# A change to a kernel

A Trainium2 kernel in raw Bass. Each change is traced through the code before it is run; then its result is given, and at the end why.

## The inputs

From the reference program:

~~~python
kernel_name = 'mk_xattn_ffn_d1_seqx_r2_7bd3d2'
~~~

The reference program's inputs, by name, type and shape:

~~~text
x: float32 [4, 1024, 1024]
ctx_2048: float32 [4, 1024, 1024]
mask_BxS2_ik0: int32 [4, 1024]
L0_xattn_Wq: float32 [1024, 1024]
L0_xattn_bq: float32 [1024]
L0_xattn_Wk: float32 [1024, 1024]
L0_xattn_bk: float32 [1024]
L0_xattn_Wv: float32 [1024, 1024]
L0_xattn_bv: float32 [1024]
L0_xattn_Wo: float32 [1024, 1024]
L0_xattn_bo: float32 [1024]
L0_xattn_ln_gamma: float32 [1024]
L0_xattn_ln_beta: float32 [1024]
L0_xattn_residual_scale: float32 []
L0_ffn_gate_weight: float32 [64, 1024]
L0_ffn_w_gate: float32 [64, 1024, 384]
L0_ffn_w_up: float32 [64, 1024, 384]
L0_ffn_w_down: float32 [64, 384, 1024]
~~~

## The kernel

This version passes the check below. Parts that the changes do not touch are left out, as marked.

~~~python
from contextlib import ExitStack
import math
import numpy as np
import concourse.bass as bass
from concourse import mybir
F32, F32R = mybir.dt.float32, mybir.dt.float32r
I32, U32 = mybir.dt.int32, mybir.dt.uint32
ALU, ACT, AX = mybir.AluOpType, mybir.ActivationFunctionType, mybir.AxisListType
P = 128
HD = 64
HALF = 512
TOPK = 8
W = 32
G = P // W
# ... lines 15 to 19 left out
class Scope:
# ... lines 21 to 23 left out
    def sb(self, name, shape, dt=F32):
        return self.stack.enter_context(self.nc.sbuf_tensor(f"{self.name}_{name}", shape, dt))
    def ps(self, name, shape, dt=F32):
        return self.stack.enter_context(self.nc.psum_tensor(f"{self.name}_ps_{name}", shape, dt))
    def sem(self, name):
        self.sems.append(self.nc.alloc_semaphore(f"{self.name}_{name}"))
        return self.sems[-1]
# ... lines 31 to 33 left out
def f32(ap):
    return ap.bitcast(F32)
def grouped(rows, s):
    n = rows.shape[1] // G
    return rows[:, s * n:(s + 1) * n, :].rearrange("o (j a) i -> a (o j) i", a=W)
def in_chunks(rows):
    return rows.rearrange("p (j s a) -> p j s a", s=G, a=W)
def by_quarter(rows):
# ... lines 42 to 53 stand in the diff
    STORES = (4, 1, 4)
    with ExitStack() as st:
        s = Scope(nc, st, "proj")
        w_raw = s.sb("w_raw", [P, PIECES, CP, HALF])
        w_hi, w_lo = s.sb("w_hi", [P, C, H], F32R), s.sb("w_lo", [P, C, H], F32R)
        a_raw = s.sb("a_raw", [P, C, HALF])
# ... lines 60 to 82 stand in the diff
        def blocks(eng, body):
            for p in (K, V, Q):
                body(p, 0, 0)
                with eng.Fori(0, NB // 2 - 1) as i:
                    body(p, i, 1)
                    body(p, i + 1, 0)
                body(p, NB // 2 - 1, 1)
        def is_first(t2, b):
            return known(t2) and b == 0
        def is_last(t2, b):
            return known(t2) and b == 1
        def following(p, t2, b):
            if is_last(t2, b):
                return (p + 1, 0, 0) if p < Q else None
            return (p, t2 + b, 1 - b)
# ... lines 98 to 104 stand in the diff
            m = piece(p, half, k)
            if m >= PIECES:
                eng.wait_ge(w_lo_done, m - PIECES + 1)
            rows = weights[p][k * CP * P:(k + 1) * CP * P, half * HALF:(half + 1) * HALF]
# ... lines 109 to 122 stand in the diff
            return slice(half * HALF, (half + 1) * HALF)
        with nc.Block() as block:
            @block.gpsimd
# ... lines 126 to 140 stand in the diff
                    load_weights(pool, K, 1, k)
                def body(p, t2, b):
                    after = following(p, t2, b)
                    if after is None:
# ... lines 145 to 151 stand in the diff
                            load_weights(pool, p + 1, 0, k)
                    if p < Q and is_last(t2, b):
                        for k in range(PIECES):
                            load_weights(pool, p + 1, 1, k)
                blocks(pool, body)
            @block.sync
            def _(sp):
                for k in range(PIECES):
                    load_weights(sp, K, 0, k)
                def load_x(j, jb):
                    sp.dma_start(xin[:, jb], x[bass.ds(j * P, P), :]).then_inc(x_in[jb], 16)
                load_x(0, 0)
# ... lines 164 to 170 stand in the diff
                        sp.dma_start(vst[bass.ds((2 * t2 + b) * HALF + r * P, P), h0:h0 + HALF // HD, :],
                                     f32(vo[:, q]).rearrange("p h two d -> p h (two d)")).then_inc(stored[q], 16)
                        return
                    cols = columns(b)
                    for hh in range(2):
                        bh = t2 * NH + 2 * g + hh
                        for k, tile in enumerate((o_hi, o_lo)):
                            if p == K:
                                dst = kst[bass.ds(bh, 1), k * HD:(k + 1) * HD, cols]
                            else:
# ... lines 181 to 202 stand in the diff
                    m = piece(p, half, k)
                    if m < PIECES:
                        act.wait_ge(w_first_in[k], 16)
                    else:
                        act.wait_ge(w_in[k], 16 * (m // PIECES))
# ... lines 208 to 221 stand in the diff
                    nc.scalar.activation(o_hi[:, q], acc[:, g % BANKS], ACT.Identity,
                                         bias=(bias_k if p == K else bias_q)[:, g:g + 1]).then_inc(o_hi_done, 1)
# ... lines 224 to 234 stand in the diff
                act.wait_ge(bias_in, 48)
                act.wait_ge(eps_ready, 1)
                def body(p, t2, b):
                    after = following(p, t2, b)
# ... lines 239 to 245 stand in the diff
                        if after and g < PIECES:
                            high(*after, g)
                        if is_last(t2, b) and after and g in (3, 4):
                            weights_high(p + 1, 0, 2 * (g - 3))
# ... lines 250 to 258 stand in the diff
                def weights_low(p, half, k):
                    dve.wait_ge(w_hi_done, piece(p, half, k) + 1)
                    where = (slice(None), chunks(k), columns(half))
# ... lines 262 to 271 stand in the diff
                        dve.wait_ge(o_hi_done, n + 1)
                        nc.vector.tensor_tensor(vo[:, q, :, 1], v32[:, q].rearrange("p (h d) -> p h d", d=HD),
                                                f32(vo[:, q, :, 0]), ALU.subtract).then_inc(o_lo_done, 1)
                        return
                    dve.wait_ge(o_hi_done, n + 1)
                    nc.vector.scalar_tensor_tensor(
                        out=o_lo[:, q], in0=acc[:, g % BANKS], scalar=(bias_k if p == K else bias_q)[:, g:g + 1], in1=f32(o_hi[:, q]),
                        op0=ALU.add, op1=ALU.subtract).then_inc(o_lo_done, 1)
                def layernorm(t2, b, g):
                    j, jb = norm_tile(t2, b, g), g // 2 % 2
                    dve.wait_ge(x_in[jb], 16 * (LN // 2 * (2 * t2 + b) + g // 4 + 1))
                    for h in range(HV):
                        nc.vector.bn_stats(stats[:, jb, h], xin[:, jb, columns(h)]).then_inc(stats_done, 1)
                    dve.wait_ge(stats_done, HV * (j + 1))
                    dve.sem_inc(dve_passed, 1)
                    nc.vector.bn_aggr(mv[:, jb], stats[:, jb]).then_inc(mv_done, 1)
                    dve.wait_ge(std_done, j + 1)
# ... lines 289 to 296 stand in the diff
                    low(K, 0, 0, k)
                    weights_low(K, 0, k)
                dve.wait_ge(bias_in, 48)
                def body(p, t2, b):
                    after = following(p, t2, b)
# ... lines 302 to 308 stand in the diff
                        if after and g < PIECES:
                            low(*after, g)
                        if is_last(t2, b) and after and g in (3, 4):
                            weights_low(p + 1, 0, 2 * (g - 3))
                            weights_low(p + 1, 0, 2 * (g - 3) + 1)
                        if p == K and g % 2 == 0:
                            layernorm(t2, b, g)
                blocks(dve, body)
            @block.tensor
# ... lines 318 to 326 stand in the diff
                                pe.wait_ge(a_lo_done, n * PIECES + c // CP + 1)
                            if is_first(t2, b) and r == 0 and c % CP == 0:
                                pe.wait_ge(w_lo_done, piece(p, half, c // CP) + 1)
                            if p == V:
                                hi, lo = (a[:, b, c, r * P:(r + 1) * P] for a in (a_hi, a_lo))
                                mhi, mlo = (w[:, c, columns(half)] for w in (w_hi, w_lo))
                            else:
                                hi, lo = (w[:, c, g * P:(g + 1) * P] for w in (w_hi, w_lo))
                                mhi, mlo = a_hi[:, b, c], a_lo[:, b, c]
                            o_ = acc[:, g % BANKS]
                            nc.tensor.matmul(o_, hi, mhi, start=(c == 0), stop=False)
# ... lines 338 to 353 stand in the diff
    NH, C, HV = NHB // B, S // P, S // HALF
    NPAIR = NHB // 2
    with ExitStack() as st:
# ... lines 357 to 363 left out
        H = NH * HD
# ... lines 365 to 376 left out
        stored = [s.sem(f"stored{i}") for i in range(2)]
        w_in, w_hi_done, w_lo_done = s.sem("w_in"), s.sem("w_hi_done"), s.sem("w_lo_done")
        sums_in, inverted, inverses_stored, first_in = s.sem("sums_in"), s.sem("inverted"), s.sem("inverses_stored"), s.sem("first_in")
        ctx_v = ctxst.rearrange("(c p) t -> p c t", p=P)
# ... lines 381 to 387 left out
        with nc.Block() as block:
            @block.sync
            def _(sp):
                sp.dma_start(m_int[:], mask).then_inc(mask_in, 16)
                def load_scores(i, bt, b):
                    bh = bt * NH + 2 * i + b
                    sp.dma_start(f32(kt[:, b]), kst[bass.ds(bh, 1)].rearrange("o p t -> (o p) t")).then_inc(kq_in[b], 16)
# ... lines 395 to 398 left out
                def load_values(i, bt, b):
                    for k in range(2):
                        src = vst_v[bt, :, :, bass.ds(2 * i + b, 1), k * HD:(k + 1) * HD]
# ... lines 402 to 431 left out
                for b in range(2):
                    sp.dma_start(x_t[:, b], x[b * P:(b + 1) * P, :]).then_inc(first_in, 16)
                    sp.dma_start(c_raw[:, b], ctx_v[:, :, b * P:(b + 1) * P]).then_inc(first_in, 16)
                    for k in range(2):
                        src = rsums[b].rearrange("(c k) n -> k c n", k=2)[k].partition_broadcast(HD)
# ... lines 437 to 464 left out
            def _(pe):
                def scores(pair, u):
# ... lines 467 to 472 left out
                    for h in range(HV):
                        cols = slice(h * HALF, (h + 1) * HALF)
                        nc.tensor.matmul(sc[:, u % 2, cols], kt[:, b, c * P:(c + 1) * P], qh[:, b, cols], start=True, stop=False)
                        last = nc.tensor.matmul(sc[:, u % 2, cols], kt[:, b, c * P:(c + 1) * P], ql[:, b, cols], start=False, stop=True)
                    last.then_inc(scores_done, 1)
                def values(pair, u, first):
# ... lines 479 to 484 left out
                    for h in range(HV):
# ... lines 486 to 488 left out
                        last = nc.tensor.matmul(o[:, b, cols], stationary(b, c, 1), p_hi[:, u % 2, cols], start=False, stop=(c == C - 1))
# ... lines 490 to 529 left out
            def _(dve):
# ... lines 531 to 543 left out
                for b in range(2):
                    z = (1 - b) * HD
                    nc.vector.memset(f32(v[:, b, :, z:z + HD]), float(np.float32(1.0 + 1e-8)))
                    last = nc.vector.memset(f32(v[:, b, :, z + 2 * HD:z + 3 * HD]), 0.0)
# ... lines 548 to 588 left out
def output_pass(nc, ctxst, sums, rsums, w_hi, w_lo, c_raw, r_t, x_t, bo, gamma, beta, rscale, x, gateT, acc, h2st, table, dir_sb, raw_first, w_first):
    H, T = ctxst.shape
    C, NT, E, HV = H // P, T // P, gateT.shape[1], H // HALF
    NCOL = 3
    n_at, base_at, last_at, row_at = directory(E)
    with ExitStack() as st:
# ... lines 595 to 605 left out
        rs_raw, rs_sb, eps = s.sb("rs_raw", [P, 1]), s.sb("rs", [P, 1]), s.sb("eps", [P, 1])
        ident, ones, before = s.sb("ident", [P, P]), s.sb("ones", [P, P]), s.sb("before", [P, P])
        ones_rows = s.sb("ones_rows", [P, P], F32R)
        stats, mv, std, rstd = s.sb("stats", [P, 2, HV, 6]), s.sb("mv", [P, 2, 2]), s.sb("std", [P, 2, 1]), s.sb("rstd", [P, 2, 1])
# ... lines 610 to 614 left out
        row_e, record = s.sb("row_e", [P, E]), s.sb("record", [P, 2, TOPK, 2])
        fill, zeros = s.sb("fill", [P, P, 2]), s.sb("zeros", [P, P])
        tile_id, cmp, started = s.sb("tile_id", [P, NCOL]), s.sb("cmp", [P, NCOL, E]), s.sb("started", [P, NCOL])
        first_of, row_f, row_i = s.sb("first_of", [P, NCOL]), s.sb("row_f", [P, NCOL]), s.sb("row_i", [P, NCOL], I32)
        cnt, tiles_i, tiles_f, upto, base = s.sb("cnt", [P, E]), s.sb("tiles_i", [P, E], I32), s.sb("tiles_f", [P, E]), s.sb("upto", [P, E]), s.sb("base", [P, E])
        o = s.ps("o", [P, 2, H])
        tps, lps, pps = s.ps("tps", [P, C, P]), s.ps("lps", [P, HALF]), s.ps("pps", [P, HALF])
        sums_in, inverted, inverses_stored = s.sem("sums_in"), s.sem("inverted"), s.sem("inverses_stored")
        c_in, x_in = [s.sem(f"c_in{i}") for i in range(2)], [s.sem(f"x_in{i}") for i in range(2)]
# ... lines 624 to 628 left out
        t_done, h2T_done, logits_done, diff_done, e8_done = s.sem("t_done"), s.sem("h2T_done"), s.sem("logits_done"), s.sem("diff_done"), s.sem("e8_done")
        route_step, mask_done, record_done, pos_done, slot_step, slot_done = s.sem("route_step"), s.sem("mask_done"), s.sem("record_done"), s.sem("pos_done"), s.sem("slot_step"), s.sem("slot_done")
        stored, scattered = [s.sem(f"stored{i}") for i in range(2)], [s.sem(f"scattered{i}") for i in range(2)]
# ... lines 632 to 635 left out
        ctx_v = ctxst.rearrange("(c p) t -> p c t", p=P)
# ... lines 637 to 640 left out
        def known(v):
            return isinstance(v, int)
# ... lines 643 to 656 left out
        with nc.Block() as block:
# ... lines 658 to 664 left out
                def load_x(i, b):
                    sp.dma_start(x_t[:, b], x[bass.ds(i * P, P), :]).then_inc(x_in[b], 16)
# ... lines 667 to 750 left out
            def _(pe):
# ... lines 752 to 766 left out
                def transpose(j, b):
                    pe.wait_ge(h2_done, j + 1)
                    for c in range(C):
                        last = nc.tensor.transpose(tps[:, c], h2[:, b, c * P:(c + 1) * P], ident[:])
                    last.then_inc(t_done, 1)
                def logits_of(j):
# ... lines 773 to 777 left out
                    for c in range(C):
                        last = nc.tensor.matmul(lps[:, 0:E], h2T[:, c], gate_sb[:, c], start=(c == 0), stop=(c == C - 1))
# ... lines 780 to 983 left out
def experts_pass(nc, h2st, hst, table, dir_sb, raw_first, w_gate, w_up, w_down, acc):
    E, H, I = w_gate.shape
    C, CI, HV = H // P, I // P, H // HALF
    n_at, base_at, last_at, row_at = directory(E)
    NDIR = dir_sb.shape[1]
    MAX_TILES = NDIR - row_at - 1
    with ExitStack() as st:
        s = Scope(nc, st, "moe")
        raw_g, raw_u = raw_first
        raw_d = s.sb("raw_d", [P, CI, H])
        gu_hi, gu_lo = s.sb("gu_hi", [P, 2, 2, C, I], F32R), s.sb("gu_lo", [P, 2, 2, C, I], F32R)
# ... lines 995 to 999 left out
        rec_g, rec_w, rec_s = s.sb("rec_g", [P, G, 2]), s.sb("rec_w", [P, 2]), s.sb("rec_s", [P, 2])
        group, rows = s.sb("group", [P, 1]), s.sb("rows", [P, G], I32)
        hidden_g = s.sb("hidden_g", [P, G, I // G])
        gate_ps, up_ps, hT_ps = s.ps("gate", [P, HALF]), s.ps("up", [P, HALF]), s.ps("hT", [P, G * P])
        turned, y_ps = s.ps("turned", [P, H]), s.ps("y", [P, H])
# ... lines 1005 to 1010 left out
        raw_in = [s.sem(f"raw_in{i}") for i in range(3)]
        ready, zeroed, pool_passed, sp_passed = s.sem("ready"), s.sem("zeroed"), s.sem("pool_passed"), s.sem("sp_passed")
        rows_done, turned_done, hidden_stored, hidden_in = s.sem("rows_done"), s.sem("turned_done"), s.sem("hidden_stored"), s.sem("hidden_in")
        act_passed = s.sem("act_passed")
        w_hi_done, w_lo_done = s.sem("w_hi_done"), s.sem("w_lo_done")
        rec_g_in, rec_w_in, rec_s_in, gathered, added = s.sem("rec_g_in"), s.sem("rec_w_in"), s.sem("rec_s_in"), s.sem("gathered"), s.sem("added")
        xT_hi_done, xT_lo_done = s.sem("xT_hi_done"), s.sem("xT_lo_done")
# ... lines 1018 to 1031 stand in the diff
                body(1, 1, True, True)
            with eng.Fori(1 if peel else 0, E // 2 - 1) as h:
                body(2 * h, 0, True, True)
                body(2 * h + 1, 1, True, True)
            body(E - 2, 0, True, False)
            body(E - 1, 1, False, False)
        def expert_tiles(eng, e, first_tile, tile):
            n = eng.value_load(dir_sb[0:1, bass.ds(n_at + e, 1)], min_val=1, max_val=REGION // P)
            base = eng.value_load(dir_sb[0:1, bass.ds(base_at + e, 1)], min_val=0, max_val=MAX_TILES - 64)
            first_tile(base)
            with eng.If(n > 1):
                with eng.Fori(1, n) as j:
                    tile(base + j)
        with nc.Block() as block:
            @block.sync
            def _(sp):
                def record_groups(rows):
                    for k in range(G):
                        sp.dma_start(rec_g[k * W:(k + 1) * W], rows.rearrange("(g b) w -> b g w", b=W)).then_inc(rec_g_in, 16)
                record_groups(table[REGION:REGION + P, :])
                sp.dma_start(rec_w[:], table[REGION:REGION + P, :]).then_inc(rec_w_in, 16)
                for loaded in raw_in[:2]:
                    sp.sem_inc(loaded, 16)
                sp.sem_inc(hidden_stored, 16)
                sp.sem_inc(hidden_in, 16 * G)
                for k in range(G):
                    sp.dma_start(raw_d[k * W:(k + 1) * W], grouped(w_down[0:1], k)).then_inc(raw_in[2], 16)
                last_tile = sp.value_load(dir_sb[0:1, last_at:last_at + 1], min_val=E - 1, max_val=MAX_TILES - 2)
# ... lines 1060 to 1062 left out
                def record(dst, t, sem):
                    sp.dma_start(dst[:], record_rows(t)).then_inc(sem, 16)
                for t in range(3):
                    sp.wait_ge(rows_done, t + 1)
                    record_groups(record_rows(t + 1))
                def tile(t, is_first=False):
                    sp.wait_ge(hidden_done, t + 2)
                    sp.wait_ge(hidden_in, 16 * G * (t + 1))
# ... lines 1071 to 1086 stand in the diff
                def expert(e, b, has_next, has_second):
                    expert_tiles(sp, e, lambda t: tile(t, isinstance(e, int) and e == 0), tile)
                experts(sp, expert, peel=True)
                sp.wait_ge(added, 16 * last_tile + 16)
                record(rec_s, last_tile, rec_s_in)
                sp.wait_ge(rec_w_in, 16 * last_tile + 32)
                sp.sem_inc(sp_passed, 1)
                sp.wait_ge(rec_g_in, 16 * G * last_tile + 5 * 16 * G)
                sp.sem_inc(sp_passed, 1)
                sp.wait_ge(gathered, 16 * G * last_tile + 4 * 16 * G)
                sp.sem_inc(sp_passed, 1)
                sp.wait_ge(added, 16 * last_tile + 32)
                sp.sem_inc(sp_passed, 1)
            @block.gpsimd
            def _(pool):
                last_tile = pool.value_load(dir_sb[0:1, last_at:last_at + 1], min_val=E - 1, max_val=MAX_TILES - 2)
                def gather(t):
                    pool.wait_ge(rec_g_in, 16 * G * (t + 1))
                    pool.wait_ge(turned_done, t)
                    pool.sem_inc(pool_passed, 1)
                    nc.gpsimd.tensor_scalar(rows[:], rec_g[:].bitcast(I32)[:, :, 0], float(G), group[:], ALU.mult, ALU.add).then_inc(rows_done, 1)
                    pool.wait_ge(rows_done, t + 1)
                    pool.sem_inc(pool_passed, 1)
                    for g in range(G):
                        nc.gpsimd.indirect_dma_start(
                            out=tokens[:, g * (H // G):(g + 1) * (H // G)], out_offset=None, in_=h2_quarters,
                            in_offset=bass.IndirectOffsetOnAxis(ap=rows[:, g:g + 1], axis=0)).then_inc(gathered, 16)
                def add(t):
                    pool.wait_ge(rec_s_in, 16 * (t + 2))
                    pool.sem_inc(pool_passed, 1)
                    pool.wait_ge(y_done, t + 3)
                    pool.sem_inc(pool_passed, 1)
                    nc.gpsimd.indirect_dma_start(
                        out=acc[:, :], out_offset=bass.IndirectOffsetOnAxis(ap=rec_s[:].bitcast(I32)[:, 0:1], axis=0),
                        in_=y[:], in_offset=None, compute_op=ALU.add).then_inc(added, 16)
                pool.wait_ge(ready, G)
                gather(0)
                nc.gpsimd.memset(f32(d_lo[:, 1]), 0.0).then_inc(zeroed, 1)
# ... lines 1125 to 1132 stand in the diff
                def down(t, b):
                    pe.wait_ge(hT_lo_done, t + 2)
                    pe.wait_ge(y_done, t + 2)
                    for h in range(HV):
                        cols = slice(h * HALF, (h + 1) * HALF)
                        for c in range(CI):
                            nc.tensor.matmul(y_ps[:, cols], hT_hi[:, c], d_hi[:, b, c, cols], start=(c == 0), stop=False)
                            nc.tensor.matmul(y_ps[:, cols], hT_hi[:, c], d_lo[:, b, c, cols], start=False, stop=False)
                            last = nc.tensor.matmul(y_ps[:, cols], hT_lo[:, c], d_hi[:, b, c, cols], start=False, stop=(c == CI - 1))
                    last.then_inc(down_done, 1)
                def tile(t, b, b_before, e=None):
                    pe.wait_ge(xT_lo_done, t + 1)
# ... lines 1145 to 1152 stand in the diff
                        last.then_inc(gu_done, 1)
                    down(t - 1, b_before)
                    if e is not None:
                        pe.wait_ge(w_lo_done, PIECES * e + PIECES)
                pe.wait_ge(zeroed, 3)
                def expert(e, b, has_next, has_second):
# ... lines 1159 to 1164 stand in the diff
                def split(e, b, lo, hi):
                    for n, (raw, loaded, high, low) in enumerate(pieces(b)):
                        if lo <= n < hi:
                            act.wait_ge(loaded, (16 * G if loaded is raw_in[2] else 16) * (e + 1))
                            nc.scalar.copy(high, raw).then_inc(w_hi_done, 1)
                def tokens_high(t):
                    act.wait_ge(turned_done, t + 1)
                    if not (isinstance(t, int) and t == 0):
                        act.wait_ge(gu_done, 2 * t)
                    nc.scalar.copy(by_group(xT_hi), xT_ps).then_inc(xT_hi_done, 1)
                def output(t, is_first=False):
                    act.wait_ge(down_done, t + 2)
# ... lines 1177 to 1215 stand in the diff
                last_tile = act.value_load(dir_sb[0:1, last_at:last_at + 1], min_val=E - 1, max_val=MAX_TILES - 2)
                output(last_tile)
            @block.vector
            def _(dve):
                def split(e, b, lo, hi):
                    for n, (raw, loaded, high, low) in enumerate(pieces(b)):
                        if lo <= n < hi:
                            dve.wait_ge(w_hi_done, PIECES * e + n + 1)
                            nc.vector.tensor_tensor(low, raw, f32(high), ALU.subtract).then_inc(w_lo_done, 1)
# ... lines 1225 to 1227 left out
                def turn_tokens(t):
# ... lines 1229 to 1231 left out
                    nc.vector.transpose(turned[:], tokens[:]).then_inc(turned_done, 1)
# ... lines 1233 to 1236 left out
                def tile(t, e=None, b=None):
                    dve.wait_ge(silu_done, t + 1)
                    dve.wait_ge(gu_done, 2 * t + 2)
                    dve.wait_ge(hidden_stored, 16 * (t + 1))
                    dve.wait_ge(rec_w_in, 16 * (t + 1))
# ... lines 1242 to 1255 stand in the diff
                for k in range(G):
                    nc.vector.memset(group[k * W:(k + 1) * W], float(k)).then_inc(ready, 1)
# ... lines 1258 to 1267 stand in the diff
                        expert_tiles(dve, e, lambda t: tile(t, e + 1, 1 - b), tile)
                        split(e + 1, 1 - b, GU, PIECES)
                    else:
                        expert_tiles(dve, e, tile, tile)
                experts(dve, expert)
def cross_attention_and_experts(nc, x, ctxT, mask, wqT, bq, wkT, bk, wvT, bv, woT, bo, gamma, beta, rscale,
                                gateT, w_gate, w_up, w_down, out):
    H, T = ctxT.shape
    B, E = mask.shape[1], w_gate.shape[0]
# ... lines 1277 to 1288 stand in the diff
        raw_first = [raw[:, k * (H // P) * I:(k + 1) * (H // P) * I].rearrange("p (c i) -> p c i", i=I) for k in range(2)]
        dir_sb = first.sb("dir", [1, directory(E)[-1] + 1 + 3 * P], I32)
        with ExitStack() as st:
            ahead = Scope(nc, st, "ahead")
# ... lines 1293 to 1298 left out
def kernel(**inputs):
# ... lines 1300 to 1303 left out
    B, S, H = x.shape
    T = B * S
    def transposed(name):
        return given[name].reshape(-1, H).T
# ... lines 1308 to 1333 left out
~~~

## The check

Each version is built for the chip and then run in the instruction-level simulator with its race detector on. The run must end, and the outputs must be finite and agree with the reference within bounds. A version can fail by a data race, a semaphore race, a deadlock, NaN or inf, wrong values, a read of memory that it has not written, or a refusal by the build. The simulator fills memory that was never written with NaN and refuses most reads of bytes that still belong to an earlier tile.

## Change 1, to the kernel above

~~~diff
--- before.py
+++ after.py
@@ -42,12 +42,13 @@
     return rows.rearrange("p (s j a) -> p j s a", s=G, a=W)
 def row_broadcast(dram_row, n):
     return dram_row.broadcast_to([P, n])
-def projections_pass(nc, ctxT, x, wkT, wvT, wqT, bk, bv, bq, xnT, kst, vst, qst):
+def projections_pass(nc, ctxT, x, wkT, wvT, wqT, bk, bv, bq, xnst, kst, vst, qst):
     H, T = ctxT.shape
     C = H // P
     NB = T // HALF
     NH = H // HD
-    G, BANKS, PIECES, LN = C, 4, 4, HALF // P
+    ROUNDS, BANKS, PIECES, LN = C, 4, 4, HALF // P
+    GROUPS = HALF // W
     CP = C // PIECES
     HV = H // HALF
     K, V, Q = range(3)
@@ -60,23 +61,24 @@
         a_hi, a_lo = s.sb("a_hi", [P, 2, C, HALF], F32R), s.sb("a_lo", [P, 2, C, HALF], F32R)
         o, v32 = s.sb("o", [P, 2, 2 * HALF], F32R), s.sb("v32", [P, 2, HALF])
         bias_k, bias_q, bias_v = s.sb("bias_k", [P, C]), s.sb("bias_q", [P, C]), s.sb("bias_v", [P, H])
-        xin, xn, xT = s.sb("xin", [P, 2, H]), s.sb("xn", [P, 2, H]), s.sb("xT", [P, 2, C, P])
+        rows = s.sb("rows", [P, 4, H])
+        xin, xn = rows[:, 0:2], rows[:, 2:4]
+        xg = rows[:].rearrange("p q n -> p (q n)").rearrange("p (g n) -> p g n", g=GROUPS)
         stats, mv = s.sb("stats", [P, 2, HV, 6]), s.sb("mv", [P, 2, 2])
-        std, rstd, eps, ident = s.sb("std", [P, 2, 1]), s.sb("rstd", [P, 2, 1]), s.sb("eps", [P, 1]), s.sb("ident", [P, P])
-        acc, tps = s.ps("acc", [P, BANKS, HALF]), s.ps("tps", [P, 2, C, P])
+        std, rstd, eps = s.sb("std", [P, 2, 1]), s.sb("rstd", [P, 2, 1]), s.sb("eps", [P, 1])
+        acc = s.ps("acc", [P, BANKS, HALF])
         o_hi, o_lo = o[:, :, 0:HALF], o[:, :, HALF:2 * HALF]
         vo = o[:].rearrange("p q (h two d) -> p q h two d", two=2, d=HD)
         w_first_in, w_in, a_in = [s.sem(f"w_first_in{k}") for k in range(PIECES)], [s.sem(f"w_in{k}") for k in range(PIECES)], [s.sem(f"a_in{k}") for k in range(PIECES)]
-        x_in, xT_stored = [s.sem(f"x_in{b}") for b in range(2)], [s.sem(f"xT_stored{b}") for b in range(2)]
-        bias_in, eps_ready, zeroed, ident_ready = s.sem("bias_in"), s.sem("eps_ready"), s.sem("zeroed"), s.sem("ident_ready")
+        x_in, xn_stored = [s.sem(f"x_in{b}") for b in range(2)], [s.sem(f"xn_stored{b}") for b in range(2)]
+        bias_in, eps_ready, xg_in = s.sem("bias_in"), s.sem("eps_ready"), s.sem("xg_in")
         w_hi_done, w_lo_done, a_hi_done, a_lo_done = s.sem("w_hi_done"), s.sem("w_lo_done"), s.sem("a_hi_done"), s.sem("a_lo_done")
         stats_done, mv_done, std_done, rstd_done = s.sem("stats_done"), s.sem("mv_done"), s.sem("std_done"), s.sem("rstd_done")
-        xn_done, t_done, xT_done = s.sem("xn_done"), s.sem("t_done"), s.sem("xT_done")
+        xn_done, turned_done = s.sem("xn_done"), s.sem("turned_done")
         product_done, v32_done, o_hi_done, o_lo_done = s.sem("product_done"), s.sem("v32_done"), s.sem("o_hi_done"), s.sem("o_lo_done")
         stored = [s.sem(f"stored{q}") for q in range(2)]
         dve_passed, sp_passed = s.sem("dve_passed"), s.sem("sp_passed")
-        sources = [src.rearrange("(c p) t -> p c t", p=P) for src in (ctxT, ctxT, xnT)]
-        xnT_v = sources[Q]
+        ctx_v = ctxT.rearrange("(c p) t -> p c t", p=P)
         weights = (wkT, wvT, wqT)
         def known(v):
             return isinstance(v, int)
@@ -98,7 +100,7 @@
         def number(p, t2, b):
             return p * NB + 2 * t2 + b
         def stores_before(p, t2, b, g):
-            return 16 * (sum(STORES[i] * NB * G // 2 for i in range(p)) + STORES[p] * ((2 * t2 + b) * (G // 2) + g // 2))
+            return 16 * (sum(STORES[i] * NB * ROUNDS // 2 for i in range(p)) + STORES[p] * ((2 * t2 + b) * (ROUNDS // 2) + g // 2))
         def piece(p, half, k):
             return (2 * p + half) * PIECES + k
         def load_weights(eng, p, half, k):
@@ -109,14 +111,16 @@
             eng.dma_start(w_raw[:, k], rows.rearrange("(c p) n -> p c n", p=P)).then_inc(w_in[k] if m >= PIECES else w_first_in[k], 16)
         def norm_tile(t2, b, g):
             return LN * (2 * t2 + b) + g // 2 if g % 2 == 0 else None
-        def transposed_tile(p, t2, b, g):
-            if g % 2 == 0 or p == Q or p == V and not (is_first(t2, b) and g == 1) or p == K and is_first(t2, b) and g == 1:
-                return None
-            if p == V:
-                return LN * NB - 1
-            return LN * (2 * t2 + b) + (g - 3) // 2
-        def stored_tiles(p, t2, b, g):
-            return LN // 2 * (NB if p == V else 2 * t2 + b) + (g - 3) // 2 // 2
+        def turned(p, k):
+            raw = a_raw[:, chunks(k)]
+            if p < Q:
+                return raw
+            return raw.rearrange("p c t -> p (c t)").rearrange("p (g c b) -> p c g b", g=GROUPS, b=W)
+        def split(p, tile, b, k):
+            piece = tile[:, b, chunks(k)]
+            if p < Q:
+                return piece
+            return piece.rearrange("p c (g b) -> p c g b", b=W)
         def chunks(k):
             return slice(k * CP, (k + 1) * CP)
         def columns(half):
@@ -126,15 +130,18 @@
             def _(pool):
                 def load(p, t2, b):
                     n, t = number(p, t2, b), 2 * t2 + b
+                    if p == Q:
+                        if not is_first(t2, b):
+                            pool.wait_ge(turned_done, PIECES * t)
+                        for k in range(P // W):
+                            part = xnst[bass.ds(t * HALF, HALF), k * (H * W // P):(k + 1) * (H * W // P)]
+                            pool.dma_start(xg[k * W:(k + 1) * W], part.rearrange("(g b) n -> b g n", b=W)).then_inc(xg_in, 16)
+                        return
                     for k in range(PIECES):
                         if not (known(n) and n == 0):
                             pool.wait_ge(a_lo_done, (n - 1) * PIECES + k + 1)
-                        pool.dma_start(a_raw[:, chunks(k)], sources[p][:, chunks(k), bass.ds(t * HALF, HALF)]).then_inc(a_in[k], 16)
+                        pool.dma_start(a_raw[:, chunks(k)], ctx_v[:, chunks(k), bass.ds(t * HALF, HALF)]).then_inc(a_in[k], 16)
                 load(K, 0, 0)
-                nc.gpsimd.memset(ident[:], 0.0).then_inc(zeroed, 1)
-                pool.wait_ge(zeroed, 1)
-                nc.gpsimd.affine_select(out=ident[:], in_=ident[:], compare_op=ALU.not_equal, fill=1.0, base=0,
-                                        pattern=[[-1, P]], channel_multiplier=1).then_inc(ident_ready, 1)
                 for dst, src in ((bias_k, bk), (bias_q, bq), (bias_v, row_broadcast(bv, H))):
                     pool.dma_start(dst[:], src).then_inc(bias_in, 16)
                 for k in range(PIECES):
@@ -145,7 +152,7 @@
                         return
                     if p == V and is_last(t2, b):
                         for j in range(2):
-                            pool.wait_ge(xT_stored[j], 16 * LN * NB // 2)
+                            pool.wait_ge(xn_stored[j], 16 * LN * NB // 2)
                     load(*after)
                     if p < Q and is_first(t2, b):
                         for k in range(PIECES):
@@ -164,7 +171,7 @@
                 load_x(1, 1)
                 def store(p, t2, b, g):
                     n, q = number(p, t2, b), g % 2
-                    sp.wait_ge(o_lo_done, n * G + g + 1)
+                    sp.wait_ge(o_lo_done, n * ROUNDS + g + 1)
                     if p == V:
                         half, r = g // LN, g % LN
                         h0 = half * (HALF // HD)
@@ -181,22 +188,18 @@
                                 dst = qst[bass.ds(bh, 1), k, :, cols]
                             sp.dma_start(dst.rearrange("o d t -> (o d) t"), f32(tile[hh * HD:(hh + 1) * HD, q])).then_inc(stored[q], 16)
                 def body(p, t2, b):
-                    for g in range(G):
+                    for g in range(ROUNDS):
                         store(p, t2, b, g)
-                        if p == K and g % 2 == 0 and not (is_last(t2, b) and g // 2 + 2 >= LN):
-                            j = norm_tile(t2, b, g)
+                        if p == K and g % 2 == 0:
+                            j, jb = norm_tile(t2, b, g), g // 2 % 2
                             sp.wait_ge(xn_done, j + 1)
                             sp.sem_inc(sp_passed, 1)
-                            load_x(j + 2, g // 2 % 2)
-                        j = transposed_tile(p, t2, b, g)
-                        if j is not None:
-                            jb = (g - 3) // 2 % 2
-                            sp.wait_ge(xT_done, j + 1)
-                            sp.sem_inc(sp_passed, 1)
-                            sp.dma_start(xnT_v[:, :, bass.ds(j * P, P)], xT[:, jb]).then_inc(xT_stored[jb], 16)
+                            sp.dma_start(xnst[bass.ds(j * P, P), :], xn[:, jb]).then_inc(xn_stored[jb], 16)
+                            if not (is_last(t2, b) and g // 2 + 2 >= LN):
+                                load_x(j + 2, jb)
                 blocks(sp, body)
                 for q in range(2):
-                    sp.wait_ge(stored[q], 16 * sum(STORES) * NB * G // 2)
+                    sp.wait_ge(stored[q], 16 * sum(STORES) * NB * ROUNDS // 2)
             @block.scalar
             def _(act):
                 def weights_high(p, half, k):
@@ -208,14 +211,17 @@
                     nc.scalar.copy(w_hi[:, chunks(k), columns(half)], w_raw[:, k]).then_inc(w_hi_done, 1)
                 def high(p, t2, b, k):
                     n = number(p, t2, b)
-                    act.wait_ge(a_in[k], 16 * (n + 1))
-                    nc.scalar.copy(a_hi[:, b, chunks(k)], a_raw[:, chunks(k)]).then_inc(a_hi_done, 1)
+                    if p < Q:
+                        act.wait_ge(a_in[k], 16 * (n + 1))
+                    else:
+                        act.wait_ge(turned_done, (2 * t2 + b) * PIECES + k + 1)
+                    nc.scalar.copy(split(p, a_hi, b, k), turned(p, k)).then_inc(a_hi_done, 1)
                 def evacuate(p, t2, b, g):
-                    n, q = number(p, t2, b) * G + g, g % 2
+                    n, q = number(p, t2, b) * ROUNDS + g, g % 2
                     if not (p == K and is_first(t2, b) and g < 2):
                         act.wait_ge(stored[q], stores_before(p, t2, b, g))
                     if p == V:
-                        act.wait_ge(v32_done, (2 * t2 + b) * G + g + 1)
+                        act.wait_ge(v32_done, (2 * t2 + b) * ROUNDS + g + 1)
                         nc.scalar.copy(vo[:, q, :, 0], v32[:, q].rearrange("p (h d) -> p h d", d=HD)).then_inc(o_hi_done, 1)
                         return
                     act.wait_ge(product_done, n + 1)
@@ -224,11 +230,6 @@
                 def root(j, jb):
                     act.wait_ge(mv_done, j + 1)
                     nc.scalar.activation(std[:, jb], mv[:, jb, 1:2], ACT.Sqrt, bias=eps[:]).then_inc(std_done, 1)
-                def transposed(j, jb, tiles_before):
-                    act.wait_ge(t_done, j + 1)
-                    if not (known(tiles_before) and tiles_before == 0):
-                        act.wait_ge(xT_stored[jb], 16 * tiles_before)
-                    nc.scalar.copy(xT[:, jb], tps[:, jb]).then_inc(xT_done, 1)
                 for k in range(PIECES):
                     high(K, 0, 0, k)
                     weights_high(K, 0, k)
@@ -239,7 +240,7 @@
                     if is_first(t2, b):
                         weights_high(p, 1, 0)
                         weights_high(p, 1, 1)
-                    for g in range(G):
+                    for g in range(ROUNDS):
                         evacuate(p, t2, b, g)
                         if is_first(t2, b) and g < 2:
                             weights_high(p, 1, 2 + g)
@@ -250,9 +251,6 @@
                             weights_high(p + 1, 0, 2 * (g - 3) + 1)
                         if p == K and g % 2 == 0:
                             root(norm_tile(t2, b, g), g // 2 % 2)
-                        j = transposed_tile(p, t2, b, g)
-                        if j is not None:
-                            transposed(j, (g - 3) // 2 % 2, stored_tiles(p, t2, b, g))
                 blocks(act, body)
             @block.vector
             def _(dve):
@@ -262,10 +260,16 @@
                     nc.vector.tensor_tensor(w_lo[where], w_raw[:, k], f32(w_hi[where]), ALU.subtract).then_inc(w_lo_done, 1)
                 def low(p, t2, b, k):
                     dve.wait_ge(a_hi_done, number(p, t2, b) * PIECES + k + 1)
-                    nc.vector.tensor_tensor(a_lo[:, b, chunks(k)], a_raw[:, chunks(k)], f32(a_hi[:, b, chunks(k)]),
+                    nc.vector.tensor_tensor(split(p, a_lo, b, k), turned(p, k), f32(split(p, a_hi, b, k)),
                                             ALU.subtract).then_inc(a_lo_done, 1)
+                def turn(p, t2, b, k):
+                    n = number(p, t2, b)
+                    dve.wait_ge(xg_in, 16 * (P // W) * (2 * t2 + b + 1))
+                    dve.wait_ge(a_lo_done, (n - 1) * PIECES + k + 1)
+                    columns_of_piece = slice(k * CP * W, (k + 1) * CP * W)
+                    nc.vector.transpose(a_raw[:, chunks(k)].rearrange("p c t -> p (c t)"), xg[:, :, columns_of_piece]).then_inc(turned_done, 1)
                 def evacuate(p, t2, b, g):
-                    n, q = number(p, t2, b) * G + g, g % 2
+                    n, q = number(p, t2, b) * ROUNDS + g, g % 2
                     if p == V:
                         dve.wait_ge(product_done, n + 1)
                         nc.vector.tensor_tensor(v32[:, q], acc[:, g % BANKS], bias_v[:, columns(g // LN)], ALU.add).then_inc(v32_done, 1)
@@ -289,8 +293,8 @@
                     nc.vector.reciprocal(rstd[:, jb], std[:, jb]).then_inc(rstd_done, 1)
                     dve.wait_ge(rstd_done, j + 1)
                     if not (is_first(t2, b) and g < 4):
-                        dve.wait_ge(t_done, j - 1)
-                    nc.vector.tensor_scalar(xn[:, jb], xin[:, jb], mv[:, jb, 0:1], rstd[:, jb],
+                        dve.wait_ge(xn_stored[jb], 16 * (LN // 2 * (2 * t2 + b) + g // 4))
+                    nc.vector.tensor_scalar(by_quarter(xn[:, jb]), in_chunks(xin[:, jb]), mv[:, jb, 0:1], rstd[:, jb],
                                             ALU.subtract, ALU.mult).then_inc(xn_done, 1)
                 nc.vector.memset(eps[:], EPS).then_inc(eps_ready, 1)
                 for k in range(PIECES):
@@ -302,7 +306,9 @@
                     if is_first(t2, b):
                         weights_low(p, 1, 0)
                         weights_low(p, 1, 1)
-                    for g in range(G):
+                    for g in range(ROUNDS):
+                        if after and after[0] == Q and g < PIECES:
+                            turn(*after, g)
                         evacuate(p, t2, b, g)
                         if is_first(t2, b) and g < 2:
                             weights_low(p, 1, 2 + g)
@@ -318,9 +324,9 @@
             def _(pe):
                 def body(p, t2, b):
                     n = number(p, t2, b)
-                    for g in range(G):
+                    for g in range(ROUNDS):
                         if not (p == K and is_first(t2, b) and g < BANKS):
-                            pe.wait_ge(o_lo_done, n * G + g - BANKS + 1)
+                            pe.wait_ge(o_lo_done, n * ROUNDS + g - BANKS + 1)
                         half, r = g // LN, g % LN
                         for c in range(C):
                             if g == 0 and c % CP == 0:
@@ -338,16 +344,6 @@
                             nc.tensor.matmul(o_, hi, mlo, start=False, stop=False)
                             last = nc.tensor.matmul(o_, lo, mhi, start=False, stop=(c == C - 1))
                         last.then_inc(product_done, 1)
-                        j = transposed_tile(p, t2, b, g)
-                        if j is not None:
-                            jb = (g - 3) // 2 % 2
-                            pe.wait_ge(xn_done, j + 1)
-                            if not (p == K and is_first(t2, b) and g < 7):
-                                pe.wait_ge(xT_done, j - 1)
-                            for c in range(C):
-                                last = nc.tensor.transpose(tps[:, jb, c], xn[:, jb, c * P:(c + 1) * P], ident[:])
-                            last.then_inc(t_done, 1)
-                pe.wait_ge(ident_ready, 1)
                 blocks(pe, body)
 def attention_pass(nc, kst, qst, vst, mask, ctxst, sums, rsums, B, S, woT, w_first, wo_hi, wo_lo, x, c_raw, r_t, x_t):
     NHB = kst.shape[0]
@@ -1018,14 +1014,15 @@
         gu_done, silu_done, hidden_done = s.sem("gu_done"), s.sem("silu_done"), s.sem("hidden_done")
         hT_done, hT_hi_done, hT_lo_done = s.sem("hT_done"), s.sem("hT_hi_done"), s.sem("hT_lo_done")
         down_done, y_done = s.sem("down_done"), s.sem("y_done")
+        CHUNKS = C // 2
+        GU = 2 * C // CHUNKS
+        PIECES = GU + CI
         def pieces(b):
             for k, raw in enumerate((raw_g, raw_u)):
-                for c in range(0, C, 2):
-                    yield raw[:, c:c + 2], raw_in[k], gu_hi[:, b, k, c:c + 2], gu_lo[:, b, k, c:c + 2]
+                for c in range(0, C, CHUNKS):
+                    yield raw[:, c:c + CHUNKS], raw_in[k], gu_hi[:, b, k, c:c + CHUNKS], gu_lo[:, b, k, c:c + CHUNKS]
             for c in range(CI):
                 yield raw_d[:, c], raw_in[2], d_hi[:, b, c], d_lo[:, b, c]
-        GU = C
-        PIECES = GU + CI
         def experts(eng, body, peel=False):
             if peel:
                 body(0, 0, True, True)
@@ -1071,16 +1068,16 @@
                     sp.sem_inc(sp_passed, 1)
                     sp.dma_start(hst[:, :], hidden[:]).then_inc(hidden_stored, 16)
                     record(rec_w, t + 1, rec_w_in)
-                    if not is_first:
-                        sp.wait_ge(added, 16 * t)
-                    sp.sem_inc(sp_passed, 1)
-                    record(rec_s, t - 1, rec_s_in)
                     sp.wait_ge(hidden_stored, 16 * (t + 2))
                     sp.wait_ge(hT_done, t + 1)
                     sp.sem_inc(sp_passed, 1)
                     for k in range(G):
                         part = hst[:, k * (I // G):(k + 1) * (I // G)].rearrange("(g b) n -> b g n", b=W)
                         sp.dma_start(hidden_g[k * W:(k + 1) * W], part).then_inc(hidden_in, 16)
+                    if not is_first:
+                        sp.wait_ge(added, 16 * t)
+                    sp.sem_inc(sp_passed, 1)
+                    record(rec_s, t - 1, rec_s_in)
                     sp.wait_ge(rows_done, t + 4)
                     sp.sem_inc(sp_passed, 1)
                     record_groups(record_rows(t + 4))
@@ -1125,8 +1122,8 @@
                 gather(1)
                 gather(2)
                 with pool.Fori(0, last_tile + 1) as t:
+                    add(t - 1)
                     gather(t + 3)
-                    add(t - 1)
                 add(last_tile)
             @block.tensor
             def _(pe):
@@ -1145,8 +1142,8 @@
                     pe.wait_ge(hidden_done, t + 1)
                     for k, o in enumerate((gate_ps, up_ps)):
                         for c in range(C):
-                            if e is not None and c % 2 == 0:
-                                pe.wait_ge(w_lo_done, PIECES * e + k * (C // 2) + c // 2 + 1)
+                            if e is not None and c % CHUNKS == 0:
+                                pe.wait_ge(w_lo_done, PIECES * e + (k * C + c) // CHUNKS + 1)
                             nc.tensor.matmul(o[:, 0:I], xT_hi[:, c], gu_hi[:, b, k, c], start=(c == 0), stop=False)
                             nc.tensor.matmul(o[:, 0:I], xT_hi[:, c], gu_lo[:, b, k, c], start=False, stop=False)
                             last = nc.tensor.matmul(o[:, 0:I], xT_lo[:, c], gu_hi[:, b, k, c], start=False, stop=(c == C - 1))
@@ -1159,6 +1156,7 @@
                     expert_tiles(pe, e, lambda t: tile(t, b, 1 - b, e), lambda t: tile(t, b, b))
                 experts(pe, expert)
                 last_tile = pe.value_load(dir_sb[0:1, last_at:last_at + 1], min_val=E - 1, max_val=MAX_TILES - 2)
+                pe.sem_inc(gu_done, 1)
                 down(last_tile, (E - 1) % 2)
             @block.scalar
             def _(act):
@@ -1177,39 +1175,50 @@
                     if not is_first:
                         act.wait_ge(added, 16 * (t + 1))
                     nc.scalar.copy(y[:], y_ps[:]).then_inc(y_done, 1)
-                def load_gate_up(e):
-                    act.wait_ge(w_lo_done, PIECES * (e - 1) + GU)
-                    for k, (raw, src) in enumerate(((raw_g, w_gate), (raw_u, w_up))):
-                        act.dma_start(raw[:], src[bass.ds(e, 1)].rearrange("o (c p) i -> p (o c) i", p=P)).then_inc(raw_in[k], 16)
+                def load_gate_up(e, k):
+                    act.wait_ge(w_lo_done, PIECES * (e - 1) + (k + 1) * GU // 2)
+                    raw, src = ((raw_g, w_gate), (raw_u, w_up))[k]
+                    act.dma_start(raw[:], src[bass.ds(e, 1)].rearrange("o (c p) i -> p (o c) i", p=P)).then_inc(raw_in[k], 16)
                 def load_down(e):
                     act.wait_ge(w_lo_done, PIECES * (e - 1) + PIECES)
                     act.sem_inc(act_passed, 1)
                     for s in range(G):
                         act.dma_start(raw_d[s * W:(s + 1) * W], grouped(w_down[bass.ds(e, 1)], s)).then_inc(raw_in[2], 16)
-                def tile(t, e=None, b=None, more=False, is_first=False):
+                def gated(t):
                     act.wait_ge(gu_done, 2 * t + 1)
                     act.wait_ge(hidden_done, t + 1)
                     nc.scalar.activation(silu[:], gate_ps[:, 0:I], ACT.Silu).then_inc(silu_done, 1)
-                    tokens_high(t + 1)
-                    if e is not None:
-                        split(e, b, 0, GU)
-                    output(t - 1, is_first)
+                def turned_high(t):
                     act.wait_ge(hT_done, t + 2)
                     nc.scalar.copy(by_group(hT_hi), hT_v).then_inc(hT_hi_done, 1)
+                def tile(t):
+                    tokens_high(t + 1)
+                    output(t - 1)
+                    turned_high(t)
+                    gated(t + 1)
+                def first_tile(t, e, b, more, is_first):
+                    tokens_high(t + 1)
+                    load_down(e)
+                    split(e, b, 0, 2)
+                    output(t - 1, is_first)
+                    split(e, b, 2, 3)
+                    turned_high(t)
+                    split(e, b, 3, GU)
+                    gated(t + 1)
                     if more:
-                        load_gate_up(e + 1)
+                        load_gate_up(e + 1, 0)
+                        load_gate_up(e + 1, 1)
                 act.sem_inc(y_done, 1)
-                split(0, 0, 0, C // 2)
+                split(0, 0, 0, GU // 2)
                 tokens_high(0)
-                split(0, 0, C // 2, PIECES)
-                load_gate_up(1)
-                load_down(1)
+                split(0, 0, GU // 2, PIECES)
+                load_gate_up(1, 0)
+                load_gate_up(1, 1)
+                gated(0)
                 def expert(e, b, has_next, has_second):
                     if has_next:
-                        expert_tiles(act, e, lambda t: tile(t, e + 1, 1 - b, has_second, isinstance(e, int) and e == 0), tile)
+                        expert_tiles(act, e, lambda t: first_tile(t, e + 1, 1 - b, has_second, isinstance(e, int) and e == 0), tile)
                         split(e + 1, 1 - b, GU, PIECES)
-                        if has_second:
-                            load_down(e + 2)
                     else:
                         expert_tiles(act, e, tile, tile)
                 experts(act, expert, peel=True)
@@ -1242,14 +1251,18 @@
                     nc.vector.scalar_tensor_tensor(out=hidden[:], in0=silu[:], scalar=rec_w[:, 1:2], in1=up_ps[:, 0:I],
                                                    op0=ALU.mult, op1=ALU.mult).then_inc(hidden_done, 1)
                     tokens_low(t + 1)
+                    if e is not None:
+                        split(e, b, 0, 1)
                     turn_tokens(t + 2)
                     if e is not None:
-                        split(e, b, 0, GU // 2)
+                        split(e, b, 1, 2)
                     turn_hidden(t)
                     if e is not None:
-                        split(e, b, GU // 2, GU)
+                        split(e, b, 2, 3)
                     dve.wait_ge(hT_hi_done, t + 1)
                     nc.vector.tensor_tensor(by_group(hT_lo), hT_v, f32(by_group(hT_hi)), ALU.subtract).then_inc(hT_lo_done, 1)
+                    if e is not None:
+                        split(e, b, 3, GU)
                 dve.sem_inc(hidden_done, 1)
                 dve.sem_inc(hT_lo_done, 1)
                 dve.sem_inc(hT_done, 1)
@@ -1258,10 +1271,10 @@
                 nc.vector.memset(f32(d_hi[:, 1]), 0.0).then_inc(zeroed, 1)
                 nc.vector.memset(f32(hT_hi[:]), 0.0)
                 nc.vector.memset(f32(hT_lo[:]), 0.0).then_inc(zeroed, 1)
-                split(0, 0, 0, C // 2)
+                split(0, 0, 0, GU // 2)
                 turn_tokens(0)
                 tokens_low(0)
-                split(0, 0, C // 2, PIECES)
+                split(0, 0, GU // 2, PIECES)
                 turn_tokens(1)
                 def expert(e, b, has_next, has_second):
                     if has_next:
@@ -1277,12 +1290,12 @@
     S, NH = T // B, H // HD
     def scratch(name, shape, dt=F32):
         return nc.dram_tensor(name, shape, dt, kind="Internal").ap()
-    xnT = scratch("xnT", (H, T))
+    xnst = scratch("xnst", (T, H))
     kst, qst, vst = scratch("kst", (B * NH, 2 * HD, S)), scratch("qst", (B * NH, 2, HD, S)), scratch("vst", (T, NH, 2 * HD))
     ctxst, sums, rsums = scratch("ctxst", (H, T)), scratch("sums", (T // P, NH, P)), scratch("rsums", (T // P, NH, P))
     h2st, hst, table = scratch("h2st", (T + P, H)), scratch("hst", (P, w_gate.shape[2])), scratch("table", (table_regions(E) * REGION, 2))
     I = w_gate.shape[2]
-    projections_pass(nc, ctxT, x, wkT, wvT, wqT, bk, bv, bq, xnT, kst, vst, qst)
+    projections_pass(nc, ctxT, x, wkT, wvT, wqT, bk, bv, bq, xnst, kst, vst, qst)
     with ExitStack() as first_st:
         first = Scope(nc, first_st, "first")
         raw = first.sb("raw", [P, 2 * H // P * I])
~~~

### Trace

1. The hunks, in order.
- Projections signature: `xnT` becomes `xnst`, the local `G` becomes `ROUNDS`, `GROUPS = HALF // W`.
- Buffers: `xin`, `xn` and `xg` share `rows`. `xT`, `ident` and PSUM `tps` go. Semaphores `xn_stored`, `xg_in` and `turned_done` arrive.
- `turned` and `split` give the access patterns of a Q piece.
- Pool: Q loads fill `xg` by quarters, the identity build goes, and the wait moves to `xn_stored`.
- SP: stores `xn` to `xnst`.
- ACT: `high` has a Q branch, `transposed` goes.
- DVE: `low` has a new layout, `turn` is added, and layernorm waits on `xn_stored` and writes by quarter.
- PE: the transposes go.
- Experts: `CHUNKS`, `GU`, `PIECES`; SP record order; Pool `add` before `gather`; PE wait index and `pe.sem_inc(gu_done, 1)`; ACT `gated`, `first_tile` and split loads; DVE split points.
- Scratch `xnst` is (T, H).

2. Layout of the Q input, taking H = 1024 as a sample (C = 8, CP = 2). `by_quarter(xn) <- in_chunks(xin)` puts feature 128j+32s+a at column 256s+32j+a. `xg[k*W:(k+1)*W]` gets token 32g+b at partition 32k+b, column n of quarter k. The 32×32 block transpose of columns 64k' to 64k'+63 gives partition 32k+a, flat place 64g+32c+b, feature 128(2k'+c)+32k+a. `turned` reads `(g c b) -> c g b`, and `split` writes token 32g+b of chunk c. This is exactly the layout of chunk c with token along the free axis. The input holds 16·64 = 1024 elements and the output 2·512 = 1024. The Trainium skill gives the DVE transpose as 32×32 blocks, SBUF to SBUF, which is what the layout needs.

3. Does `xg` overwrite live `xin` or `xn`? The first Q load follows `pool.wait_ge(xn_stored[j], 16 * LN * NB // 2)` for both buffers. Each block stores 4 tiles, 2 per buffer, so NB blocks give 2·NB = LN·NB/2 stores: all of them. A store follows `xn_done`, which follows every read of `xin` and its load. The same wait covers the DRAM write of `xnst` before its reads. `xg` is 4H elements, the size of `rows`, and the four k loads fill all 128 partitions.

4. Can the `xg_in` wait mix loads? Load t waits `turned_done >= 4t`, all pieces of t-1, and those turns had waited for the full `64*t`. Two loads are never in flight together. `turn` waits `64*(t+1)`. For the first, middle and last t the values are 64, 64(t+1), 64·NB, with NB loads made.

5. Is `a_raw` free at `turn`? It waits `a_lo_done >= (n-1)*4+k+1`, the previous block's `low` of that piece, which itself followed the ACT copy. Those lows were issued one body earlier, so DVE cannot block on a later instruction. ACT then waits `turned_done >= 4t+k+1` and `low` waits `a_hi_done`. In body (V, last) and in each Q body except the last, `after[0] == Q` holds, so each Q block is turned once.

6. Layernorm WAR on `xn`: `16*(2*blk + g//4)`. Block 0, g=4, jb=0 waits 16, one store. Block 1, g=0 waits 32, two stores. g=6, jb=1 in block 1 waits 48, three. All match. SP makes each store after `xn_done >= j+1`, and the next load of `xin[jb]` comes behind the same wait. No cycle appears: tile j needs the store of j-2 and its own load, both issued earlier by SP.

7. Leftover names. The local `G` is replaced everywhere shown. `rows` inside `load_weights` is a local. `xT` and `tps` have no remaining user in the printed lines. Space shrinks in SBUF and PSUM.

8. Weight pieces: `GU = 4`, two for gate and two for up. PE waits `PIECES*e + (k*8+c)//4 + 1`: 1, 2, 3, 4 for the four chunk starts, the order `pieces` yields. `load_gate_up(e, k)` waits for 2 then 4 pieces of e-1, right for overwriting `raw_g` then `raw_u`. `load_down(e)` waits for all of e-1, is called for e = 1 to E-1 once each, and `split` expects 64(e+1).

9. Does `split` for the next expert overwrite weights in use? `tokens_high(t+1)` waits `gu_done >= 2t+2` first, so the prior expert's gate and up products are over. The down pieces follow `output(t-1)`, whose `down_done >= t+1` covers the last down that used the other buffer.

10. Cycle test of a first tile t. ACT: tokens, pieces 0-1, output(t-1), piece 2, `turned_high`, piece 3, `gated(t+1)`. DVE: hidden, tokens_low, piece 0, turn_tokens(t+2), piece 1, turn_hidden, piece 2, hT_lo, piece 3. `gated(t+1)` needs PE's gate product of t+1: `xT_lo_done >= t+2`, `hidden_done >= t+2` and pieces 0-1, all supplied earlier. PE's preceding down(t-1) needs `y_done >= t+1`, from output(t-2). No cycle.

11. Pool and SP. `add(t-1)` needs `rec_s_in >= 16(t+1)` and `y_done >= t+2`. SP issues that record in tile t before its `rows_done >= t+4` wait, and ACT's output(t-1) does not need `gather(t+3)`. `turn_tokens(t+2)` uses the gather of iteration t-1 (the preamble's for t=0). SP's `added >= 16t` comes from `add(t-2)`. Each closes.

12. The surplus `gated(last+1)` waits `gu_done >= 2·last+3`. Products give 2·last+2 and `pe.sem_inc(gu_done, 1)` gives the last one. `hidden_done` is 1+last+1, as needed. It reads old but written `gate_ps`, and no later PE write to that bank exists. `gated(0)` needs `gu_done` 1 and `hidden_done` 1, which the initial `sem_inc` supplies.

13. Can that `sem_inc` overtake the last up product and satisfy DVE's `gu_done >= 2·last+2`? The Trainium skill's PSUM page says a sequencer increment is no completion signal for a matmul before it. Between them lie down(last-1), whose waits do not depend on the up product, and a register load. If `sem_inc` is sequencer-only, early passing is possible; the printed lines do not settle how it is lowered. Both increments come from one engine in program order, so whether the checker separates them is open. This remains the main risk.

14. Weighing. Layouts, counts and cycles close. The riskiest new data access is `xg` over `xin`/`xn`, closed by `pool.wait_ge(xn_stored[j], 16 * LN * NB // 2)`. The remaining doubt is a semaphore race on `gu_done`, possible but not certain. The forecast is a pass.

Verdict before the run: it passes the check (chance of passing: 66 in 100).

### Result

The version failed with a semaphore race.

~~~text
SemaphoreRace: PE (I-17347) increments semaphore 121:moe_gu_done from 572 to 573 and is not ordered after Activation (I-18039)'s wait for it >= 571, which can be met by PE (I-17290) (incremented it to 571) and also by this update: on hardware the wait may pass after either.
~~~

## Trying a fix

Step 13 found this fault. PE's sem_inc brings moe_gu_done from 572 to 573; Activation's wait for 571, gated(last_tile), needs the last gate product. It must follow both products' increments, so PE should wait for 2 * last_tile + 2, here 572. No second printed place shows the slip.

~~~diff
--- before.py
+++ after.py
@@ -1157,4 +1157,5 @@
                 experts(pe, expert)
                 last_tile = pe.value_load(dir_sb[0:1, last_at:last_at + 1], min_val=E - 1, max_val=MAX_TILES - 2)
+                pe.wait_ge(gu_done, 2 * last_tile + 2)
                 pe.sem_inc(gu_done, 1)
                 down(last_tile, (E - 1) % 2)
~~~

The count 572 is reached only when every gate and up product has completed, so the surplus increment comes after all increments that the waits for 571 and 572 count. The wait needs nothing beyond matmuls PE has already issued, so it closes no cycle, and Activation's wait for 573 is still met before its last output. No buffer or count changes. The remaining risk is a different fault hidden behind this message. Chance of passing: 88 in 100.

The patched version passed the check.

The run confirms that ordering the surplus increment after the products' increments ends the report; the patched version was not run on a chip. The patch cures the fault. "It must follow both products' increments" is too strong: for the wait for 571, following that wait would also do. The new wait holds back only the increment, since `down(last_tile)` needs `hT_lo_done` at `last_tile + 2`, which already follows both products.

## Why change 1 failed

The check's rule decides: an increment that a wait did not count is safe when ordered after that wait, or after the increments it counted. Before the change `gu_done` rose only with matmuls, which complete in program order, and the printed lines hold no standalone increment of it.

The Trainium skill's PSUM page says a sequencer increment can fire while an earlier matmul is in flight. Whether the queued matmuls allow such overtaking on a chip is unclear.

The trace in hindsight. Step 13 reached the right line and stopped short. It tested DVE's `gu_done >= 2·last+2`, correctly saw that the waits of `down(last-1)` do not depend on the up product, then left the matter open because "Both increments come from one engine in program order". That is dispatch order; the PSUM page it cites denies that it is completion order.

It never tested ACT's wait of `2 * t + 1` in `gated(last_tile)`, the wait the message names. Step 12 checked that the counts suffice for the surplus call and for `gated(0)`, not who else waits lower on the same semaphore. Listing those lower waits and asking what PE has waited for before the `sem_inc` would have exposed the gap: nothing there shows both last products complete. The patched version supplies that with PE's own wait on `gu_done`. Step 14 ranked a pass over an unclosed suspicion.

To carry over. When a rotated loop needs a standalone `sem_inc` to feed its surplus last wait, list every lower wait on that semaphore and see that the `sem_inc` is ordered after that wait, or after the increments that the wait counted; a correct final total and program order on the engine do not give that.
